# A change to a kernel

A Trainium2 kernel in raw Bass. Each change is traced through the code before it is run; then its result is given, and at the end why.

## The inputs

The reference program's inputs, by name, type and shape:

~~~text
x: float32 [64, 128, 256]
ctx_1024: float32 [64, 128, 256]
g_xattn: float32 [2]
g_ffn: float32 [2]
L0_ffn_w1: float32 [1024, 256]
L0_ffn_conv_w: float32 [1024, 1, 3]
L0_ffn_conv_b: float32 [1024]
L0_ffn_w2: float32 [256, 1024]
L1_xattn_Wq: float32 [256, 256]
L1_xattn_Wk: float32 [256, 256]
L1_xattn_Wv: float32 [256, 256]
L1_ffn_gate_weight: float32 [8, 256]
L1_ffn_e_score_correction_bias: float32 [8]
L1_ffn_gate_proj: float32 [8, 128, 256]
L1_ffn_up_proj: float32 [8, 128, 256]
L1_ffn_down_proj: float32 [8, 256, 128]
~~~

## The kernel

This version passes the check below. Parts that the changes do not touch are left out, as marked.

~~~python
from contextlib import ExitStack
import concourse.bass as bass
from concourse import mybir
F32 = mybir.dt.float32
F16 = mybir.dt.float16
ALU = mybir.AluOpType
ACT = mybir.ActivationFunctionType
AX = mybir.AxisListType
P = 128
TILES = 64
D = 256
DC = D // P
HEADS = 16
DH = D // HEADS
SLOT = 4 * DH
VW = 2 * DH
HG = 4
NG = HEADS // HG
PAIRS = HEADS // 2
UNROLL = 8
HID = 1024
HC = HID // P
GT = 4
# ... lines 24 to 28 left out
WS = 32.0
XS = 64.0
LN_EPS = 1e-5
MAGIC = 12582912.0
def reach(engine, semaphore, value):
    if isinstance(value, int) and value <= 0:
        return
    engine.wait_ge(semaphore, value)
# ... lines 37 to 41 left out
            step(j * period + u, u)
    for i in range(count, count + tail):
        step(i, i % period)
def head_of(g, k):
    return 8 * (g // 2) + 2 * k + g % 2, g % 2
def inside(t, count):
# ... lines 48 to 78 stand in the diff
            pool.wait_ge(const_made, 1)
            nc.gpsimd.affine_select(out=m.ident32[:, :], in_=m.ident32[:, :], pattern=[[-1, P]], compare_op=ALU.is_equal,
                                    fill=0.0, base=0, channel_multiplier=1).then_inc(const_made, 1)
            pool.wait_ge(const_made, 2)
# ... lines 83 to 100 stand in the diff
            def _(sp):
# ... lines 102 to 126 stand in the diff
        hi = ctx.enter_context(nc.sbuf_tensor("proj_hi", [P, 3, DC, D], F16))
        lo = ctx.enter_context(nc.sbuf_tensor("proj_lo", [P, 3, DC, D], F16))
        loaded, hi_ok, lo_ok, turned, copied = (sem(f"proj_{n}") for n in ("loaded", "hi_ok", "lo_ok", "turned", "copied"))
        def start_loads(sp):
            for n, name in enumerate(("L1_xattn_Wq", "L1_xattn_Wk", "L1_xattn_Wv")):
                sp.dma_start(raw[:, n, :, :], io[name].rearrange("(c p) d -> p c d", p=P)).then_inc(loaded, 16)
        deviation_stage(nc, m, sem, "deviation", start_loads)
        block = ctx.enter_context(nc.Block())
        @block.vector
        def _(dve):
            dve.wait_ge(loaded, 48)
            dve.wait_ge(hi_ok, 1)
            nc.vector.scalar_tensor_tensor(out=lo[:], in0=raw[:], scalar=WS, in1=hi[:], op0=ALU.mult, op1=ALU.subtract).then_inc(lo_ok, 1)
            for n in range(4):
                dve.wait_ge(turned, n + 1)
                dst = (w_hi, w_lo)[n // 2][:, n % 2, :]
                nc.vector.tensor_copy(dst, psum[n % 2][:, 0:6 * P]).then_inc(copied, 1)
            dve.wait_ge(copied, 4)
        @block.scalar
        def _(act):
            act.wait_ge(loaded, 48)
            nc.scalar.activation(hi[:], raw[:], ACT.Copy, scale=WS).then_inc(hi_ok, 1)
        @block.gpsimd
        def _(pool):
            make_spread(pool)
        @block.tensor
        def _(pe):
            for n in range(4):
                pe.wait_ge((hi_ok, lo_ok)[n // 2], 1)
                reach(pe, copied, n - 1)
                src = (hi, lo)[n // 2]
                for k in range(6):
                    last = nc.tensor.transpose(psum[n % 2][:, k * P:(k + 1) * P],
                                               src[:, k // 2, k % 2, (n % 2) * P:(n % 2 + 1) * P], m.ident16[:, :])
                last.then_inc(turned, 1)
# ... lines 162 to 165 left out
        def _(sp):
            sp.nop()
def attention_stage(nc, io, m, layer, sem_scope):
    L = layer
    scale = WS if layer else 1.0
    TL, SL, EL, VL = (n + L for n in (1, 2, 3, 4))
    FL, last_lag = VL + 1, VL + 2
    head = UNROLL * (-(-last_lag // UNROLL))
    with ExitStack() as ctx:
        held = []
        ctx.callback(recycle, nc, held)
        def sem(name):
            held.append(nc.alloc_semaphore(f"a{layer}_{name}"))
            return held[-1]
        def sb(name, shape, dt):
            return ctx.enter_context(nc.sbuf_tensor(f"a{layer}_{name}", shape, dt))
        def bank(name, dt=F32):
            return ctx.enter_context(nc.psum_tensor(f"a{layer}_{name}", [P, 2048 // (4 if dt == F32 else 2)], dt))
        def banks(name):
            return ctx.enter_context(nc.psum_tensor(f"a{layer}_{name}", [P, 2 * HG * P], F32))
        if layer:
            turn = q_bank = k_bank = bank("turn", F16)
        else:
            q_bank, k_bank = bank("turn0", F16), bank("turn1", F16)
# ... lines 190 to 192 left out
        def make_spread(pool):
            nc.gpsimd.memset(spread[:], scale * scale).then_inc(spread_made, 1)
            pool.wait_ge(spread_made, 1)
            nc.gpsimd.affine_select(out=spread[:], in_=spread[:], pattern=[[-1, PAIRS], [0, P]],
                                    compare_op=ALU.is_equal, fill=0.0, base=0, channel_multiplier=1).then_inc(spread_made, 1)
            pool.wait_ge(spread_made, 2)
            nc.gpsimd.affine_select(out=spread[:], in_=spread[:], pattern=[[-1, PAIRS], [0, P]],
                                    compare_op=ALU.not_equal, fill=scale * scale, base=-SLOT, channel_multiplier=1).then_inc(spread_made, 1)
            pool.wait_ge(spread_made, 3)
        if layer:
# ... lines 203 to 210 stand in the diff
        else:
            out_t = bank("out_t")
        KR, VR = 2, (4 if layer else UNROLL)
        q_stack = sb("q_stack", [P, 2, HEADS, 4, DH], F16)
        k_stack = sb("k_stack", [P, KR, HEADS, 4, DH], F16)
        q_turned = sb("q_turned", [P, 4, HEADS // 2, P], F16)
        k_turned = sb("k_turned", [P, 4, HEADS // 2, P], F16)
        normed = sb("normed", [P, 2, D], F32)
        v_pad = sb("v_pad", [P, VR, HEADS, VW], F32)
        exp32 = sb("exp32", [P, 2, NG, HG * P], F32)
        out_t_sb = sb("out_t_sb", [P, NG, P], F32)
        maxes = sb("maxes", [P, HEADS], F32)
        neg_max = sb("neg_max", [P, 2, 2, SLOT], F16)
        neg_max_t = sb("neg_max_t", [P, 2, P], F16)
        rsum = sb("rsum", [P, HEADS], F32)
# ... lines 226 to 231 stand in the diff
        q_turn, k_turn, m_turn = sem("q_turn"), sem("k_turn"), sem("m_turn")
        q_copied, k_copied, m_copied = sem("q_copied"), sem("k_copied"), sem("m_copied")
        scores_ok, max_ok, neg_ok = sem("scores_ok"), sem("max_ok"), sem("neg_ok")
        scores_t_ok, exp_ok, v_ok = sem("scores_t_ok"), sem("exp_ok"), sem("v_ok")
        values_ok, evicted, out_ok, rsum_ok, out_read, fin_ok = (sem(n) for n in (
            "values_ok", "evicted", "out_ok", "rsum_ok", "out_read", "fin_ok"))
# ... lines 238 to 259 stand in the diff
                def _(sp):
                    sp.wait_ge(cl_ok, 3 * EXPERTS)
                    load_experts(nc, sp, io, m)
            heads = lambda ap: ap.rearrange("p (h d) -> p h d", h=HEADS)
            twice = lambda ap: ap.rearrange("p (h a d) -> p h a d", h=HEADS, a=1).broadcast_to([P, HEADS, 2, DH])
            block_of = lambda g: 2 * (g % 2) + g // 2
# ... lines 266 to 268 left out
            def _(pe):
# ... lines 270 to 273 left out
                def do_scores(t, u, p):
                    if p == 0:
                        reach(pe, q_copied, t + 1)
                        reach(pe, k_copied, t + 1)
                    reach(pe, max_ok, t * 2 + p)
                    for k in range(HG):
                        for half in range(2):
                            h, _ = head_of(2 * p + half, k)
                            r = SLOT * half
                            last = nc.tensor.matmul(score[:, column(half, k)], q_turned[r:r + SLOT, u % 4, h // 2, :],
                                                    k_turned[r:r + SLOT, u % 4, h // 2, :], start=True, stop=True)
                    last.then_inc(scores_ok, 1)
                def do_scores_t(t, u, p):
# ... lines 287 to 301 left out
                def do_values(t, u):
# ... lines 303 to 313 left out
                    last.then_inc(values_ok, 1)
                def turn_out(t):
                    reach(pe, evicted, t + 1)
                    if not layer:
                        reach(pe, out_read, t)
                    for n in range(NG):
                        last = nc.tensor.transpose(out[:, n * P:(n + 1) * P], out_t_sb[:, n, :], m.ident32[:, :])
                    last.then_inc(out_ok, 1)
                def turn_stack(dst, stack, signal):
                    for n in range(PAIRS):
# ... lines 324 to 329 stand in the diff
                        reach(pe, nl_ok, t + 1)
                        reach(pe, cl_ok, t + 1)
                        reach(pe, k_copied, t - 1)
                        for n in range(4 * DC):
                            last = nc.tensor.transpose(turn[:, n * P:(n + 1) * P],
                                                       split[:, u % 2, n // DC, (n % DC) * P:(n % DC + 1) * P], m.ident16[:, :])
                        last.then_inc(s_turn, 1)
                    def project(dst, first, cols, u, source, signal):
                        for n, (part, w) in enumerate(parts):
                            for c in range(DC):
                                last = nc.tensor.matmul(dst[:, 0:cols], split_t[:, u % 2, (part + source) * DC + c, :],
                                                        w[:, c, first:first + cols], start=(n == 0 and c == 0), stop=(n == 2 and c == DC - 1))
                        last.then_inc(signal, 1)
                def step(i, u):
# ... lines 344 to 361 stand in the diff
                            reach(pe, s_copied, i)
                        elif not layer:
                            reach(pe, q_copied, i - TL)
# ... lines 365 to 392 stand in the diff
            @block.vector
            def _(dve):
                def take_max(t, p):
# ... lines 396 to 401 stand in the diff
                    uT, uS, uE, uF = ((u - lag) % UNROLL for lag in (TL, SL, EL, FL))
                    if run_exps:
                        reach(dve, m_turn, i - (EL - 1))
                        nc.vector.tensor_copy(neg_max_t[:, uE % 2, :], neg_turned).then_inc(m_copied, 1)
                    if run_project:
                        reach(dve, s_turn, i)
                        reach(dve, kv_proj, i - 2)
                        nc.vector.tensor_copy(split_t[:, (u - 1) % 2, :, :], turn[:, :].rearrange("p (n k) -> p n k", k=P)).then_inc(s_copied, 1)
                    if run_scores:
                        reach(dve, neg_ok, i - SL)
                        take_max(i - SL, 0)
                    if run_turn:
                        reach(dve, q_turn, i - (TL - 1))
                        nc.vector.tensor_copy(q_turned[:, uT % 4, :, :], q_bank[:, :].rearrange("p (n k) -> p n k", k=P)).then_inc(q_copied, 1)
                    if layer and inside(i - 2, TILES):
# ... lines 417 to 457 stand in the diff
                        nc.vector.bn_stats(m.stats[:, t, :], m.x[:, t, :])
                run_steps(dve, step, UNROLL, head, TILES, last_lag)
            @block.scalar
            def _(act):
                nc.scalar.preload_act_table(ACT.Exp)
                def do_exp(t, u, p):
                    reach(act, scores_t_ok, t * 2 + (p + 1))
                    if p == 0:
                        reach(act, values_ok, t - 1)
                    nc.scalar.activation(exp32[:, u % 2, 2 * p:2 * p + 2, :], score_t[:, :].rearrange("p (g n) -> p g n", g=2), ACT.Exp,
                                         scale=DH ** -0.5 / (scale * scale)).then_inc(exp_ok, 1)
# ... lines 469 to 481 stand in the diff
                            reach(act, k_turn, i - 1)
                            nc.scalar.activation(k_stack[:, u % KR, :, 0:3:2, :], twice(m.ctx[:, i, :]), ACT.Copy).then_inc(kh_ok, 1)
                    if layer and inside(i - 1, TILES):
# ... lines 485 to 502 stand in the diff
                        nc.scalar.activation(k_stack[:, (u - 1) % 2, :, 0:3:2, :], twice(kv_ps[:, 0:D]), ACT.Relu).then_inc(kh_ok, 1)
                    if inside(i - VL, TILES):
                        t = i - VL
# ... lines 506 to 511 stand in the diff
                def step(i, u):
                    if inside(i, TILES):
                        if layer:
                            reach(pool, ch_ok, i + 1)
                            nc.gpsimd.tensor_tensor(split[:, u % 2, 3, :], m.ctx[:, i, :], split[:, u % 2, 1, :],
                                                    ALU.subtract).then_inc(cl_ok, 1)
                        else:
                            reach(pool, kh_ok, i + 1)
                            nc.gpsimd.tensor_tensor(k_stack[:, u % KR, :, 1, :], heads(m.ctx[:, i, :]), k_stack[:, u % KR, :, 0, :],
                                                    ALU.subtract).then_inc(kl_ok, 1)
                            nc.gpsimd.tensor_tensor(v_pad[:, u % VR, :, 0:DH], heads(m.ctx[:, i, :]),
                                                    gate[:, 0:1, None].broadcast_to([P, HEADS, DH]), ALU.mult).then_inc(v_ok, 1)
                            reach(pool, qh_ok, i + 1)
# ... lines 525 to 530 stand in the diff
                    if inside(i - FL, TILES):
                        t = i - FL
                        reach(pool, out_read, t + 1)
                        nc.gpsimd.tensor_tensor(m.x[:, t, :], m.x[:, t, :], mixed[:, (u - FL) % 2, :], ALU.add).then_inc(fin_ok, 1)
                run_steps(pool, step, UNROLL, head, TILES, last_lag)
def bitnet_stage(nc, io, m):
    lag, head = 3, 4
    with ExitStack() as ctx:
        def sem(name):
            return ctx.enter_context(nc.semaphore(f"b_{name}"))
        def sb(name, shape, dt=F32):
            return ctx.enter_context(nc.sbuf_tensor(f"b_{name}", shape, dt))
        def bank(name, dt=F32):
            return ctx.enter_context(nc.psum_tensor(f"b_{name}", [P, 2048 // (4 if dt == F32 else 2)], dt))
# ... lines 545 to 555 left out
        with ExitStack() as prep:
            raw = [prep.enter_context(nc.sbuf_tensor(f"b_raw{n}", [P, 2048], F32)) for n in range(2)]
# ... lines 558 to 563 left out
            def start_loads(sp):
                sp.dma_start(raw[0][:].rearrange("p (c d) -> p c d", c=HC), io["L0_ffn_w1"].rearrange("(c p) d -> p c d", p=P)).then_inc(w1_in, 16)
                sp.dma_start(raw[1][:].rearrange("p (c d) -> p c d", c=DC), io["L0_ffn_w2"].rearrange("(c p) d -> p c d", p=P)).then_inc(w_in, 16)
                with nc.allow_non_contiguous_dma(reason="small"):
                    sp.dma_start(taps[:], io["L0_ffn_conv_w"].rearrange("(c p) a k -> p c (a k)", p=P)).then_inc(taps_in, 16)
                    sp.dma_start(conv_b[:], io["L0_ffn_conv_b"].rearrange("(c p) -> p c", p=P)).then_inc(taps_in, 16)
            deviation_stage(nc, m, sem, "deviation", start_loads)
# ... lines 571 to 614 left out
        normed = sb("normed", [P, GT, D])
# ... lines 616 to 633 left out
        with nc.Block() as block:
# ... lines 635 to 789 left out
            def _(act):
                nc.scalar.preload_act_table(ACT.Silu)
                def split(j):
# ... lines 793 to 795 left out
                def step(j, u):
                    for c in range(HC + 3):
                        if c < HC and inside(j - 1, GROUPS):
# ... lines 799 to 803 left out
                            nc.scalar.activation(hidden[:, (u - 1) % 2, c, :], hid[c % 2][:, :], ACT.Identity, scale=taps[:, c, 1:2],
                                                 bias=conv_b[:, c:c + 1])
# ... lines 806 to 851 left out
def expert_stage(nc, io, m):
    lag, head = 2, 2
    with ExitStack() as ctx:
        def sem(name):
            return ctx.enter_context(nc.semaphore(f"e_{name}"))
        def sb(name, shape, dt=F32):
            return ctx.enter_context(nc.sbuf_tensor(f"e_{name}", shape, dt))
        def bank(name, dt=F32):
            return ctx.enter_context(nc.psum_tensor(f"e_{name}", [P, 2048 // (4 if dt == F32 else 2)], dt))
# ... lines 861 to 863 left out
        wt = {name: sb(f"{name}_t", [P, 2, DC, EXPERTS * P], F16) for name in ("gate", "up")}
        down_t = sb("down_t", [P, 2, EXPERTS, D], F16)
        router = sb("router", [P, 2, DC, EXPERTS], F16)
        bias = m.router_bias
# ... lines 868 to 871 left out
        with ExitStack() as prep:
            raw, raw_r, loaded = m.expert_raw, m.router_raw, m.expert_loaded
# ... lines 874 to 900 left out
            def _(act):
                for n in range(4):
                    if n < 3:
                        act.wait_ge(loaded[n], 16 if n < 2 else 32)
                        nc.scalar.activation(hi[n][:], raw[n], ACT.Copy, scale=WS).then_inc(hi_made, 1)
                    for c in range(DC if n else 0):
                        act.wait_ge(hi_turned, 2 * (n - 1) + c + 1)
                        dst, blocks = turned_to(n - 1, 0, c)
                        nc.scalar.activation(dst, blocks(turn[c][:, :]), ACT.Copy).then_inc(hi_copied, 1)
                act.wait_ge(hi_copied, 6)
# ... lines 911 to 931 left out
            def _(pe):
                for n in range(3):
                    for part, (made, turned, copied, dst, src) in enumerate((
                            (hi_made, hi_turned, hi_copied, turn, hi), (lo_made, lo_turned, lo_copied, turn_lo, lo))):
                        pe.wait_ge(made, n + 1)
                        for c in range(DC):
                            reach(pe, copied, 2 * n + c - 1)
                            for e in range(EXPERTS):
                                last = nc.tensor.transpose(dst[c][:, e * P:(e + 1) * P], src[n][:, e, c * P:(c + 1) * P], m.ident16[:, :])
                            last.then_inc(turned, 1)
        normed = sb("normed", [P, GT, D])
# ... lines 943 to 963 left out
        with nc.Block() as block:
            @block.sync
            def _(sp):
                view = io["out"].rearrange("b s d -> s b d")
                def step(j, u):
                    if inside(j - 2, GROUPS):
                        t = j - 2
                        reach(sp, fin_ok, t + 1)
                        sp.dma_start(view[:, (t * GT):(t * GT) + GT, :] if isinstance(t, int) else view[:, bass.ds(t * GT, GT), :],
                                     m.x[:, (t * GT):(t * GT) + GT, :] if isinstance(t, int) else m.x[:, bass.ds(t * GT, GT), :]).then_inc(stored, 16)
                run_steps(sp, step, 2, head, GROUPS, lag)
                sp.wait_ge(stored, 16 * GROUPS)
# ... lines 976 to 1049 left out
            def _(dve):
# ... lines 1051 to 1064 left out
                def route(j, piece):
# ... lines 1066 to 1070 left out
                    def ranks(values, count, above, equal, before, rank):
                        theirs = values[:, :, None, :].broadcast_to([P, GT, count, count])
                        own = values[:, :, :, None].broadcast_to([P, GT, count, count])
                        first = before[:, None, :, :].broadcast_to([P, GT, count, count])
# ... lines 1075 to 1132 left out
            def _(act):
                nc.scalar.preload_act_table(ACT.Sigmoid)
                def step(j, u):
# ... lines 1136 to 1139 left out
                    for e in range(EXPERTS):
# ... lines 1141 to 1145 left out
                        if inside(j - 1, GROUPS):
                            reach(act, act3_ok, n + 1)
                            reach(act, down_ok, n - 1)
                            nc.scalar.activation(a_parts[:, e % 2, 0, :], act3[:, e % 2, :], ACT.Copy).then_inc(ahi_ok, 1)
# ... lines 1150 to 1155 left out
            def _(pool):
                def step(j, u):
                    if inside(j, GROUPS):
                        reach(pool, hi_ok, j + 1)
                        nc.gpsimd.tensor_tensor(n_parts[:, 1, :, :], normed[:], n_parts[:, 0, :, :], ALU.subtract).then_inc(lo_ok, 1)
                    for e in range(EXPERTS):
                        if inside(j - 1, GROUPS):
                            reach(pool, ahi_ok, (j - 1) * EXPERTS + (e + 1))
                            nc.gpsimd.tensor_tensor(a_parts[:, e % 2, 1, :], act3[:, e % 2, :], a_parts[:, e % 2, 0, :],
                                                    ALU.subtract).then_inc(alo_ok, 1)
                run_steps(pool, step, 2, head, GROUPS, lag)
def build_program(nc, io):
    with ExitStack() as ctx:
        m = Shared()
        def sb(name, shape, dt=F32):
            return ctx.enter_context(nc.sbuf_tensor(name, shape, dt))
        def sem(name):
            return ctx.enter_context(nc.semaphore(name))
        m.x = sb("x", [P, TILES, D])
        m.gates, m.tanh_gates = sb("gates", [P, 4]), sb("tanh_gates", [P, 4])
        m.ident32, m.ident16 = sb("ident32", [P, P]), sb("ident16", [P, P], F16)
        m.ones32 = sb("ones32", [P, P])
        m.stats = sb("stats", [P, TILES, 6])
        m.mean2 = sb("mean", [P, TILES])
        m.root = sb("root", [P, TILES])
        m.rstd2 = sb("rstd", [P, TILES])
        m.rstd, m.mean = m.rstd2[:, :], m.mean2[:, :]
        m.router_raw, m.router_bias = sb("router_raw", [P, DC, EXPERTS]), sb("router_bias", [P, EXPERTS])
# ... lines 1184 to 1190 stand in the diff
        m.rstd, m.mean = m.rstd2[:, :], m.mean2[:, :]
        attention_stage(nc, io, m, 1, sem)
        deviation_stage(nc, m, sem, "dev3")
        m.rstd, m.mean = (v[:, :].rearrange("p (j k) -> p j k", k=GT) for v in (m.rstd2, m.mean2))
        expert_stage(nc, io, m)
_INS = ["x", "ctx_1024", "g_xattn", "g_ffn", "L0_ffn_w1", "L0_ffn_conv_w", "L0_ffn_conv_b", "L0_ffn_w2",
        "L1_xattn_Wq", "L1_xattn_Wk", "L1_xattn_Wv", "L1_ffn_gate_weight", "L1_ffn_e_score_correction_bias",
        "L1_ffn_gate_proj", "L1_ffn_up_proj", "L1_ffn_down_proj"]
def kernel(**inputs):
# ... lines 1200 to 1204 left out
    arrays, io = {}, {}
    for name in _INS:
        a = np.ascontiguousarray(inputs[name])
        arrays[f"in_{name}"] = a
        io[name] = nc.dram_tensor(f"in_{name}", a.shape, mb.dt.from_np(a.dtype), kind="ExternalInput").ap()
    io["out"] = nc.dram_tensor("out", (TILES, P, D), mb.dt.float32, kind="ExternalOutput").ap()
# ... lines 1211 to 1213 left out
~~~

## The check

Each version is built for the chip and then run in the instruction-level simulator with its race detector on. The run must end, and the outputs must be finite and agree with the reference within bounds. A version can fail by a data race, a semaphore race, a deadlock, NaN or inf, wrong values, a read of memory that it has not written, or a refusal by the build. The simulator fills memory that was never written with NaN and refuses most reads of bytes that still belong to an earlier tile. The race detector takes semaphore waits and drains, with what follows from them, as order. Queue order serves between TensorE's matmuls and transposes, except in the row-tile case below; on another engine it does not order a compute instruction's write after an earlier compute instruction's read, whatever the distance. It also counts as data races, when nothing orders them, two engines on one PSUM bank and 32-partition quadrant, reads included; two matmuls from different row tiles of one tiling mode into one bank and quadrant; and two Pool instructions in which different Q7 cores both read or both write the same 16 partitions, the cores being counted from each operand's start partition. A wait on an engine's compute instruction covers its earlier compute instructions. Most reads of SBUF or PSUM bytes last written under another tensor's name are refused, padding included.

## Change 1, to the kernel above

~~~diff
--- before.py
+++ after.py
@@ -48,31 +48,39 @@
     return not isinstance(t, int) or 0 <= t < count
 class Shared:
     pass
-def load_stage(nc, io, m, sem):
-    chunks = 4
-    per = TILES // chunks
-    x_in = [sem(f"x_loaded{c}") for c in range(chunks)]
-    ctx_in = m.ctx_in = [sem(f"ctx_loaded{c}") for c in range(chunks)]
-    gates_in = sem("gates_loaded")
-    const_made = sem("constants_made")
-    tanh_made = sem("tanh_made")
+X_CUTS = (0, 16, 32, 48, 60, TILES)
+CTX_CUTS = (0, UNROLL, 32, TILES)
+def start_stage(nc, io, m, sem, fill_constants, make_spread):
+    x_in = [sem(f"x_loaded{c}") for c in range(len(X_CUTS) - 1)]
+    m.ctx_in = [sem(f"ctx_loaded{c}") for c in range(len(CTX_CUTS) - 1)]
+    gates_in, tanh_made, const_made = sem("gates_loaded"), sem("tanh_made"), sem("constants_made")
+    counted = sem("x_counted")
+    steps = deviation_signals(sem, "first")
     x_view = io["x"].rearrange("b s d -> s b d")
     ctx_view = io["ctx_1024"].rearrange("b s d -> s b d")
     with nc.Block() as block:
         @block.sync
         def _(sp):
-            for c in range(chunks):
-                sp.dma_start(m.x[:, c * per:(c + 1) * per, :], x_view[:, c * per:(c + 1) * per, :]).then_inc(x_in[c], 16)
-            for c in range(chunks):
-                sp.dma_start(m.ctx[:, c * per:(c + 1) * per, :], ctx_view[:, c * per:(c + 1) * per, :]).then_inc(ctx_in[c], 16)
-            sp.wait_ge(ctx_in[0], 16)
+            def load_x(c):
+                a, b = X_CUTS[c:c + 2]
+                sp.dma_start(m.x[:, a:b, :], x_view[:, a:b, :]).then_inc(x_in[c], 16)
+            def load_ctx(c):
+                a, b = CTX_CUTS[c:c + 2]
+                sp.dma_start(m.ctx[:, a:b, :], ctx_view[:, a:b, :]).then_inc(m.ctx_in[c], 16)
+            for c in range(len(x_in) - 1):
+                load_x(c)
+            load_ctx(0)
+            load_x(len(x_in) - 1)
+            for c in range(1, len(m.ctx_in)):
+                load_ctx(c)
         @block.scalar
         def _(act):
             act.dma_start(m.gates[:, 0:2], io["g_xattn"].rearrange("(a n) -> a n", a=1).broadcast_to([P, 2])).then_inc(gates_in, 16)
             act.dma_start(m.gates[:, 2:4], io["g_ffn"].rearrange("(a n) -> a n", a=1).broadcast_to([P, 2])).then_inc(gates_in, 16)
             act.wait_ge(gates_in, 32)
             nc.scalar.activation(m.tanh_gates[:, :], m.gates[:, :], ACT.Tanh).then_inc(tanh_made, 1)
-            act.wait_ge(tanh_made, 1)
+            nc.scalar.preload_act_table(ACT.Sqrt)
+            deviation_root(nc, act, m, steps)
         @block.gpsimd
         def _(pool):
             nc.gpsimd.memset(m.ident32[:, :], 1.0).then_inc(const_made, 1)
@@ -83,18 +91,42 @@
             nc.gpsimd.tensor_copy(m.ident16[:, :], m.ident32[:, :]).then_inc(const_made, 1)
             nc.gpsimd.memset(m.ones32[:, :], 1.0).then_inc(const_made, 1)
             pool.wait_ge(const_made, 4)
+            make_spread(pool)
         @block.vector
         def _(dve):
-            for c in range(chunks):
+            fill_constants(dve, tanh_made)
+            for c in range(len(x_in)):
                 dve.wait_ge(x_in[c], 16)
-                with dve.Fori(c * per // UNROLL, (c + 1) * per // UNROLL) as j:
-                    for u in range(UNROLL):
-                        nc.vector.bn_stats(m.stats[:, j * UNROLL + u, :], m.x[:, j * UNROLL + u, :])
+                for t in range(X_CUTS[c], X_CUTS[c + 1]):
+                    last = nc.vector.bn_stats(m.stats[:, t, :], m.x[:, t, :])
+            last.then_inc(counted, 1)
+            dve.wait_ge(counted, 1)
+            deviation_chain(nc, dve, m, steps)
+def deviation_signals(sem, name):
+    steps = Shared()
+    steps.joined, steps.biased, steps.rooted, steps.inverted = (sem(f"{name}_{n}") for n in ("joined", "biased", "rooted", "inverted"))
+    return steps
+def deviation_chain(nc, dve, m, steps):
+    even_mean, even_dev, odd_mean, odd_dev = (m.stats[:, :, k] for k in (1, 2, 4, 5))
+    nc.vector.tensor_tensor(m.mean2[:, :], even_mean, odd_mean, ALU.add).then_inc(steps.joined, 1)
+    nc.vector.tensor_tensor(m.root[:, :], even_mean, odd_mean, ALU.subtract).then_inc(steps.joined, 1)
+    nc.vector.tensor_tensor(m.rstd2[:, :], even_dev, odd_dev, ALU.add).then_inc(steps.joined, 1)
+    dve.wait_ge(steps.joined, 3)
+    nc.vector.tensor_scalar(m.mean2[:, :], m.mean2[:, :], 0.5, None, ALU.mult).then_inc(steps.joined, 1)
+    nc.vector.scalar_tensor_tensor(out=m.root[:, :], in0=m.root[:, :], scalar=D / 4.0, in1=m.root[:, :],
+                                   op0=ALU.mult, op1=ALU.mult).then_inc(steps.joined, 1)
+    dve.wait_ge(steps.joined, 5)
+    nc.vector.tensor_tensor(m.rstd2[:, :], m.rstd2[:, :], m.root[:, :], ALU.add).then_inc(steps.joined, 1)
+    dve.wait_ge(steps.joined, 6)
+    nc.vector.tensor_scalar(m.rstd2[:, :], m.rstd2[:, :], 1.0 / D, LN_EPS, ALU.mult, ALU.add).then_inc(steps.biased, 1)
+    dve.wait_ge(steps.rooted, 1)
+    nc.vector.reciprocal(m.rstd2[:, :], m.root[:, :]).then_inc(steps.inverted, 1)
+    dve.wait_ge(steps.inverted, 1)
+def deviation_root(nc, act, m, steps):
+    act.wait_ge(steps.biased, 1)
+    nc.scalar.activation(m.root[:, :], m.rstd2[:, :], ACT.Sqrt).then_inc(steps.rooted, 1)
 def deviation_stage(nc, m, sem, name, start_loads=None):
-    joined = sem(f"{name}_joined")
-    biased = sem(f"{name}_biased")
-    rooted = sem(f"{name}_rooted")
-    inverted = sem(f"{name}_inverted")
+    steps = deviation_signals(sem, name)
     with nc.Block() as block:
         if start_loads is not None:
             @block.sync
@@ -102,25 +134,10 @@
                 start_loads(sp)
         @block.vector
         def _(dve):
-            even_mean, even_dev, odd_mean, odd_dev = (m.stats[:, :, k] for k in (1, 2, 4, 5))
-            nc.vector.tensor_tensor(m.mean2[:, :], even_mean, odd_mean, ALU.add).then_inc(joined, 1)
-            nc.vector.tensor_tensor(m.root[:, :], even_mean, odd_mean, ALU.subtract).then_inc(joined, 1)
-            nc.vector.tensor_tensor(m.rstd2[:, :], even_dev, odd_dev, ALU.add).then_inc(joined, 1)
-            dve.wait_ge(joined, 3)
-            nc.vector.tensor_scalar(m.mean2[:, :], m.mean2[:, :], 0.5, None, ALU.mult).then_inc(joined, 1)
-            nc.vector.scalar_tensor_tensor(out=m.root[:, :], in0=m.root[:, :], scalar=D / 4.0, in1=m.root[:, :],
-                                           op0=ALU.mult, op1=ALU.mult).then_inc(joined, 1)
-            dve.wait_ge(joined, 5)
-            nc.vector.tensor_tensor(m.rstd2[:, :], m.rstd2[:, :], m.root[:, :], ALU.add).then_inc(joined, 1)
-            dve.wait_ge(joined, 6)
-            nc.vector.tensor_scalar(m.rstd2[:, :], m.rstd2[:, :], 1.0 / D, LN_EPS, ALU.mult, ALU.add).then_inc(biased, 1)
-            dve.wait_ge(rooted, 1)
-            nc.vector.reciprocal(m.rstd2[:, :], m.root[:, :]).then_inc(inverted, 1)
-            dve.wait_ge(inverted, 1)
+            deviation_chain(nc, dve, m, steps)
         @block.scalar
         def _(act):
-            act.wait_ge(biased, 1)
-            nc.scalar.activation(m.root[:, :], m.rstd2[:, :], ACT.Sqrt).then_inc(rooted, 1)
+            deviation_root(nc, act, m, steps)
 def projection_weights(nc, io, m, w_hi, w_lo, psum, make_spread, sem):
     with ExitStack() as ctx:
         raw = ctx.enter_context(nc.sbuf_tensor("proj_raw", [P, 3, DC, D], F32))
@@ -203,8 +220,6 @@
             w_hi, w_lo = sb("w_hi", [P, DC, 3 * D], F16), sb("w_lo", [P, DC, 3 * D], F16)
             halves = [score[:, n * HG * P:(n + 1) * HG * P].bitcast(F16) for n in range(2)]
             projection_weights(nc, io, m, w_hi, w_lo, halves, make_spread, sem)
-        else:
-            deviation_stage(nc, m, sem, "deviation")
         out = bank("out")
         if layer:
             q_ps, kv_ps, out_t = bank("q_ps"), bank("kv_ps"), out
@@ -226,6 +241,8 @@
         mixed = sb("mixed", [P, 2, D], F32)
         gate = sb("gate", [P, 1], F32)
         if layer:
+            sign, shift = sb("sign", [P, 1], F32), sb("shift", [P, TILES], F32)
+        if layer:
             split = sb("split", [P, 2, 4, D], F16)
             split_t = sb("split_t", [P, 2, 4 * DC, P], F16)
         made, nf_ok, qh_ok, ql_ok, kh_ok, kl_ok = (sem(n) for n in ("made", "nf_ok", "qh_ok", "ql_ok", "kh_ok", "kl_ok"))
@@ -238,22 +255,34 @@
         if layer:
             nh_ok, nl_ok, ch_ok, cl_ok = sem("nh_ok"), sem("nl_ok"), sem("ch_ok"), sem("cl_ok")
             s_turn, s_copied, q_proj, kv_proj = sem("s_turn"), sem("s_copied"), sem("q_proj"), sem("kv_proj")
-        with nc.Block() as block:
-            @block.vector
-            def _(dve):
-                nc.vector.memset(q_stack[:, :, :, 3, :], 0.0).then_inc(made, 1)
-                nc.vector.memset(neg_max[:], 0.0).then_inc(made, 1)
-                nc.vector.memset(k_stack[:, :, :, 3, :], 0.0).then_inc(made, 1)
-                nc.vector.memset(v_pad[:], 0.0).then_inc(made, 1)
-                dve.wait_ge(made, 4)
-                nc.vector.memset(k_stack[:, :, :, 3, 0:1], 1.0).then_inc(made, 1)
-                nc.vector.memset(v_pad[:, :, :, DH:DH + 1], 1.0).then_inc(made, 1)
-                nc.vector.tensor_scalar(gate[:], m.tanh_gates[:, layer:layer + 1], 1.0 / scale, None, ALU.mult).then_inc(made, 1)
-                dve.wait_ge(made, 7)
-            if not layer:
-                @block.gpsimd
-                def _(pool):
-                    make_spread(pool)
+        def fill_constants(dve, tanh_made=None):
+            nc.vector.memset(q_stack[:, :, :, 3, :], 0.0).then_inc(made, 1)
+            nc.vector.memset(neg_max[:], 0.0).then_inc(made, 1)
+            nc.vector.memset(k_stack[:, :, :, 3, :], 0.0).then_inc(made, 1)
+            nc.vector.memset(v_pad[:], 0.0).then_inc(made, 1)
+            dve.wait_ge(made, 4)
+            nc.vector.memset(k_stack[:, :, :, 3, 0:1], 1.0).then_inc(made, 1)
+            nc.vector.memset(v_pad[:, :, :, DH:DH + 1], 1.0).then_inc(made, 1)
+            if tanh_made is not None:
+                dve.wait_ge(tanh_made, 1)
+            nc.vector.tensor_scalar(gate[:], m.tanh_gates[:, layer:layer + 1], 1.0 / scale, None, ALU.mult).then_inc(made, 1)
+            dve.wait_ge(made, 7)
+            if layer:
+                nc.vector.scalar_tensor_tensor(out=shift[:], in0=m.mean, scalar=-1.0, in1=m.rstd, op0=ALU.mult, op1=ALU.mult).then_inc(made, 1)
+                nc.vector.tensor_scalar(sign[:], gate[:], 0.0, 2.0, ALU.is_ge, ALU.mult).then_inc(made, 1)
+                dve.wait_ge(made, 9)
+                nc.vector.tensor_scalar(sign[:], sign[:], 1.0, None, ALU.subtract).then_inc(made, 1)
+                dve.wait_ge(made, 10)
+                nc.vector.tensor_tensor(gate[:], gate[:], sign[:], ALU.mult).then_inc(made, 1)
+                nc.vector.tensor_scalar(v_pad[:, :, :, DH:DH + 1], v_pad[:, :, :, DH:DH + 1], sign[:, 0:1], None, ALU.mult).then_inc(made, 1)
+                dve.wait_ge(made, 12)
+        if layer:
+            with nc.Block() as block:
+                @block.vector
+                def _(dve):
+                    fill_constants(dve)
+        else:
+            start_stage(nc, io, m, sem_scope, fill_constants, make_spread)
         with nc.Block() as block:
             if layer:
                 @block.sync
@@ -324,6 +353,13 @@
                         last = nc.tensor.transpose(dst[:, n * P:(n + 1) * P], stack[:, 2 * n:2 * n + 2, :, :].rearrange("p h a d -> p (h a d)"),
                                                    m.ident16[:, :])
                     last.then_inc(signal, 1)
+                def turn_k(t, u):
+                    reach(pe, kl_ok, t + 1)
+                    if layer:
+                        reach(pe, q_copied, t + 1)
+                    else:
+                        reach(pe, k_copied, t)
+                    turn_stack(k_bank, k_stack[:, u % KR, :, :, :], k_turn)
                 if layer:
                     parts = ((0, w_hi), (0, w_lo), (2, w_hi))
                     def turn_split(t, u):
@@ -344,18 +380,20 @@
                     run_turn, run_scores, run_exps, run_values, run_out = (inside(i - lag, TILES) for lag in (TL, SL, EL, VL, FL))
                     run_project = layer and inside(i - 1, TILES)
                     uT, uS, uE, uV = ((u - lag) % UNROLL for lag in (TL, SL, EL, VL))
+                    if run_scores:
+                        do_scores(i - SL, uS, 0)
                     if run_exps:
                         if layer and inside(i - 2, TILES):
                             reach(pe, ql_ok, i - 1)
                         turn_maxima(i - EL, uE)
                     if run_project:
                         turn_split(i - 1, (u - 1) % UNROLL)
-                    if run_scores:
-                        do_scores(i - SL, uS, 0)
+                    if run_exps:
+                        do_scores_t(i - EL, uE, 0)
                     if layer and run_out:
                         turn_out(i - FL)
-                    if run_exps:
-                        do_scores_t(i - EL, uE, 0)
+                    if run_turn and not layer:
+                        turn_k(i - TL, uT)
                     if run_turn:
                         reach(pe, ql_ok, i - (TL - 1))
                         if run_project:
@@ -365,28 +403,24 @@
                             if run_exps:
                                 reach(pe, m_copied, i - (EL - 1))
                         turn_stack(q_bank, q_stack[:, uT % 2, :, :, :], q_turn)
-                    if run_scores:
-                        do_scores(i - SL, uS, 1)
-                    if not layer and run_out:
-                        turn_out(i - FL)
                     if run_project:
                         reach(pe, s_copied, i)
                         reach(pe, ql_ok, i - 1)
                         if run_exps:
                             reach(pe, m_copied, i - (EL - 1))
                         project(q_ps, 0, D, (u - 1) % UNROLL, 0, q_proj)
-                    if run_turn:
-                        reach(pe, kl_ok, i - (TL - 1))
-                        if layer:
-                            reach(pe, q_copied, i - (TL - 1))
-                        else:
-                            reach(pe, k_copied, i - TL)
-                        turn_stack(k_bank, k_stack[:, uT % KR, :, :, :], k_turn)
+                    if run_scores:
+                        do_scores(i - SL, uS, 1)
+                    if run_exps:
+                        do_scores_t(i - EL, uE, 1)
+                    if run_turn and layer:
+                        turn_k(i - TL, uT)
+                    if not layer and run_out:
+                        turn_out(i - FL)
                     if run_project:
                         reach(pe, v_ok, i - 1)
+                        reach(pe, kl_ok, i - 1)
                         project(kv_ps, D, 2 * D, (u - 1) % UNROLL, 1, kv_proj)
-                    if run_exps:
-                        do_scores_t(i - EL, uE, 1)
                     if run_values:
                         do_values(i - VL, uV)
                 run_steps(pe, step, UNROLL, head, TILES, last_lag)
@@ -396,6 +430,16 @@
                     reach(dve, scores_ok, t * 2 + (p + 1))
                     nc.vector.tensor_reduce(maxes[:, p * PAIRS:(p + 1) * PAIRS], score[:, :].rearrange("p (h k) -> p h k", k=P),
                                             AX.X, ALU.max).then_inc(max_ok, 1)
+                def divide(t, u):
+                    reach(dve, out_ok, t + 1)
+                    sums = out[:, :].rearrange("p (n d) -> p n d", d=VW)
+                    nc.vector.reciprocal(rsum[:, :], sums[:, :, DH]).then_inc(rsum_ok, 1)
+                    reach(dve, rsum_ok, t + 1)
+                    reach(dve, fin_ok, t - 1)
+                    nc.vector.tensor_tensor(mixed[:, u % 2, :].rearrange("p (n r d) -> p r n d", r=2, d=DH),
+                                            out[:, :].rearrange("p (r n d) -> p r n d", r=2, d=VW)[:, :, :, 0:DH],
+                                            rsum[:, :].rearrange("p (r n) -> p r n", r=2)[:, :, :, None].broadcast_to([P, 2, PAIRS, DH]),
+                                            ALU.mult).then_inc(out_read, 1)
                 def step(i, u):
                     run_front, run_project = inside(i, TILES), layer and inside(i - 1, TILES)
                     run_turn, run_scores, run_exps, run_fin = (inside(i - lag, TILES) for lag in (TL, SL, EL, FL))
@@ -417,41 +461,25 @@
                         reach(dve, kh_ok, i - 1)
                         nc.vector.scalar_tensor_tensor(out=k_stack[:, (u - 2) % 2, :, 1, :], in0=heads(kv_ps[:, 0:D]), scalar=0.0,
                                                        in1=k_stack[:, (u - 2) % 2, :, 0, :], op0=ALU.max, op1=ALU.subtract).then_inc(kl_ok, 1)
-                        reach(dve, values_ok, i - 5)
-                        nc.vector.tensor_scalar(v_pad[:, (u - 2) % VR, :, 0:DH], heads(kv_ps[:, D:2 * D]), 0.0, gate[:, 0:1],
-                                                ALU.max, ALU.mult).then_inc(v_ok, 1)
-                    if run_fin:
-                        t = i - FL
-                        reach(dve, out_ok, t + 1)
-                        sums = out[:, :].rearrange("p (n d) -> p n d", d=VW)
-                        nc.vector.reciprocal(rsum[:, :], sums[:, :, DH]).then_inc(rsum_ok, 1)
-                    if run_front:
-                        if layer:
-                            reach(dve, nh_ok, i - 1)
-                            reach(dve, nl_ok, i - 1)
-                        else:
-                            reach(dve, qh_ok, i - 1)
-                            reach(dve, ql_ok, i - 1)
+                    if not layer and run_front:
+                        reach(dve, qh_ok, i - 1)
+                        reach(dve, ql_ok, i - 1)
                         nc.vector.tensor_scalar(normed[:, u % 2, :], m.x[:, i, :], m.mean[:, bass.ds(i, 1)], m.rstd[:, bass.ds(i, 1)],
                                                 ALU.subtract, ALU.mult).then_inc(nf_ok, 1)
-                    if run_fin:
-                        reach(dve, rsum_ok, t + 1)
-                        reach(dve, fin_ok, t - 1)
-                        nc.vector.tensor_tensor(mixed[:, uF % 2, :].rearrange("p (n r d) -> p r n d", r=2, d=DH),
-                                                out[:, :].rearrange("p (r n d) -> p r n d", r=2, d=VW)[:, :, :, 0:DH],
-                                                rsum[:, :].rearrange("p (r n) -> p r n", r=2)[:, :, :, None].broadcast_to([P, 2, PAIRS, DH]),
-                                                ALU.mult).then_inc(out_read, 1)
+                    if layer and run_fin:
+                        divide(i - FL, uF)
                     if run_scores:
                         take_max(i - SL, 1)
+                        reach(dve, max_ok, (i - SL) * 2 + 2)
+                        nc.vector.tensor_scalar(neg_max[:, uS % 2, :, 0:PAIRS].rearrange("p r (a k) -> p r a k", k=HG),
+                                                maxes[:, :].rearrange("p (a r k) -> p r a k", r=2, k=HG), -1.0 / (scale * scale), None,
+                                                ALU.mult).then_inc(neg_ok, 1)
                     if run_project:
                         reach(dve, qh_ok, i)
                         nc.vector.scalar_tensor_tensor(out=q_stack[:, (u - 1) % 2, :, 2, :], in0=heads(q_ps[:, 0:D]), scalar=0.0,
                                                        in1=q_stack[:, (u - 1) % 2, :, 0, :], op0=ALU.max, op1=ALU.subtract).then_inc(ql_ok, 1)
-                    if run_scores:
-                        reach(dve, max_ok, (i - SL) * 2 + 2)
-                        nc.vector.tensor_scalar(neg_max[:, uS % 2, :, 0:PAIRS].rearrange("p r (a k) -> p r a k", k=HG),
-                                                maxes[:, :].rearrange("p (a r k) -> p r a k", r=2, k=HG), -1.0 / (scale * scale), None,
-                                                ALU.mult).then_inc(neg_ok, 1)
+                    if not layer and run_fin:
+                        divide(i - FL, uF)
                     if inside(i - last_lag, TILES):
                         t = i - last_lag
                         reach(dve, fin_ok, t + 1)
@@ -469,13 +497,16 @@
                 def step(i, u):
                     run_exps = inside(i - EL, TILES)
                     uE = (u - EL) % UNROLL
-                    if not layer and isinstance(i, int) and i == head - 1:
-                        for loaded in m.ctx_in[1:]:
+                    if not layer and isinstance(i, int) and i in (0, head - 1):
+                        for loaded in m.ctx_in[1:] if i else m.ctx_in[:1]:
                             act.wait_ge(loaded, 16)
                     if run_exps:
                         do_exp(i - EL, uE, 0)
                     if inside(i, TILES):
                         if layer:
+                            reach(act, nl_ok, i - 1)
+                            nc.scalar.activation(normed[:, u % 2, :], m.x[:, i, :], ACT.Identity, scale=m.rstd[:, bass.ds(i, 1)],
+                                                 bias=shift[:, bass.ds(i, 1)]).then_inc(nf_ok, 1)
                             reach(act, s_turn, i - 1)
                             nc.scalar.activation(split[:, u % 2, 1, :], m.ctx[:, i, :], ACT.Copy).then_inc(ch_ok, 1)
                         else:
@@ -485,18 +516,17 @@
                         reach(act, q_proj, i)
                         reach(act, q_turn, i - 2)
                         nc.scalar.activation(q_stack[:, (u - 1) % 2, :, 0:2, :], twice(q_ps[:, 0:D]), ACT.Relu).then_inc(qh_ok, 1)
-                    if layer and inside(i, TILES):
-                        reach(act, nf_ok, i + 1)
-                        nc.scalar.activation(split[:, u % 2, 0, :], normed[:, u % 2, :], ACT.Copy).then_inc(nh_ok, 1)
-                    if run_exps:
+                    if run_exps and layer:
+                        do_exp(i - EL, uE, 1)
+                    if inside(i - TL, TILES):
+                        reach(act, k_turn, i - (TL - 1))
+                        nc.scalar.activation(k_turned[:, (u - TL) % 4, :, :], k_bank[:, :].rearrange("p (n k) -> p n k", k=P), ACT.Copy).then_inc(k_copied, 1)
+                    if run_exps and not layer:
                         do_exp(i - EL, uE, 1)
                     if not layer and inside(i, TILES):
                         reach(act, nf_ok, i + 1)
                         reach(act, q_turn, i - 1)
                         nc.scalar.activation(q_stack[:, u % 2, :, 0:2, :], twice(normed[:, u % 2, :]), ACT.Copy).then_inc(qh_ok, 1)
-                    if inside(i - TL, TILES):
-                        reach(act, k_turn, i - (TL - 1))
-                        nc.scalar.activation(k_turned[:, (u - TL) % 4, :, :], k_bank[:, :].rearrange("p (n k) -> p n k", k=P), ACT.Copy).then_inc(k_copied, 1)
                     if layer and inside(i - 1, TILES):
                         reach(act, kv_proj, i)
                         reach(act, k_turn, i - 2)
@@ -506,6 +536,9 @@
                         reach(act, values_ok, t + 1)
                         reach(act, out_ok, t)
                         nc.scalar.activation(out_t_sb[:].rearrange("p n k -> p (n k)"), out_t[:, :], ACT.Copy).then_inc(evicted, 1)
+                    if layer and inside(i - 1, TILES):
+                        nc.scalar.activation(v_pad[:, (u - 1) % VR, :, 0:DH], heads(kv_ps[:, D:2 * D]), ACT.Relu,
+                                             scale=gate[:, 0:1]).then_inc(v_ok, 1)
                 run_steps(act, step, UNROLL, head, TILES, last_lag)
             @block.gpsimd
             def _(pool):
@@ -525,6 +558,9 @@
                             nc.gpsimd.tensor_tensor(q_stack[:, u % 2, :, 2, :], heads(normed[:, u % 2, :]), q_stack[:, u % 2, :, 0, :],
                                                     ALU.subtract).then_inc(ql_ok, 1)
                     if layer and inside(i, TILES):
+                        reach(pool, nf_ok, i + 1)
+                        nc.gpsimd.tensor_tensor(split[:, u % 2, 0, :], normed[:, u % 2, :], m.ones32[:, 0:1].broadcast_to([P, D]),
+                                                ALU.mult).then_inc(nh_ok, 1)
                         reach(pool, nh_ok, i + 1)
                         nc.gpsimd.tensor_tensor(split[:, u % 2, 2, :], normed[:, u % 2, :], split[:, u % 2, 0, :],
                                                 ALU.subtract).then_inc(nl_ok, 1)
@@ -1184,7 +1220,6 @@
         m.ctx = sb("ctx", [P, TILES, D])
         m.expert_raw = [m.ctx[:, n * EXPERTS:(n + 1) * EXPERTS, :] for n in range(3)]
         m.expert_loaded = [sem(f"expert_loaded{n}") for n in range(4)]
-        load_stage(nc, io, m, sem)
         attention_stage(nc, io, m, 0, sem)
         m.rstd, m.mean = (v[:, :].rearrange("p (j k) -> p j k", k=GT) for v in (m.rstd2, m.mean2))
         bitnet_stage(nc, io, m)
~~~

### Trace

1. Hunks in order.
- `load_stage` becomes `start_stage`: x loads in cuts 0/16/32/48/60/64, ctx in cuts 0/8/32/64. SP's wait on `ctx_in[0]` goes. ACT runs `deviation_root`, Pool runs `make_spread`, DVE runs `fill_constants`, unrolled `bn_stats`, `counted` and `deviation_chain`.
- `deviation_stage` is refactored with the same text, and layer 0's call is removed.
- Layer 1 gains `sign` and `shift`. `fill_constants` folds the sign into `gate` and into the ones column of `v_pad`.
- PE: `turn_k` is factored out, the step is reordered, and `reach(pe, kl_ok, i - 1)` is added before the kv projection.
- DVE: `divide` is factored out; layer 1's `normed` and `v_pad` writes leave DVE; `neg_max` moves earlier.
- ACT: ctx waits, layer 1 `normed`, the `k_turned` copy moved, the `v_pad` Relu added.
- Pool: writes `split[..0..]` and increments `nh_ok`.

2. Start stage. Is `tanh_gates` ready for `gate`? `dve.wait_ge(tanh_made, 1)` precedes the read. `bn_stats` of each cut follows `dve.wait_ge(x_in[c], 16)`, with one semaphore per DMA. `counted` rides on the last `bn_stats` and covers the earlier ones before the chain reads `m.stats`. ACT's write of `m.root` waits on `biased`, which follows the DVE's last read of `root` (joined 6).

3. ctx loads. At i=0 ACT waits `ctx_in[0]`, tiles 0..7. For layer 0, last_lag = 6 and head = 8, so i=7 waits the other two chunks before tile 8. Pool reads `m.ctx[:, i]` after `kh_ok ≥ i+1`, which follows from ACT's waits. Covered.

4. `fill_constants`, layer 1. Increments: 7, then shift and sign give 9, the subtract 10, gate and `v_pad` 12, matching the waits. `m.mean` and `m.rstd` are reset to [P,64] before layer 1 and written in `projection_weights`' deviation block. Values: g' = |g|, so Relu(|g|·v) = |g|·relu(v). The sum column holds s, so out = |g|·Σ / (s·Σ) = g·(...). Correct for either sign.

5. `normed` on ACT, layer 1. It computes x·rstd − mean·rstd. The earlier readers of slot u%2 are both Pool instructions of tile i−2. `nl_ok ≥ i−1` is the later one and covers the earlier. Pool's write of `split[:, u%2, 0]` must follow PE's `turn_split(i−2)`. ACT waits `s_turn ≥ i−1` after the `normed` write, so `nf_ok` does not carry that wait. Pool's earlier `reach(pool, ch_ok, i + 1)` in the same step does, since the `ch_ok` instruction follows that wait. PE's `nl_ok ≥ t+1` covers the write.

6. New `v_pad` Relu on ACT, tile i−1, VR = 4, VL = 5. It reads `kv_ps` after `reach(act, kv_proj, i)`. Slot (u−1)%4 last held tile i−5, read by `do_values(i−5)` in PE step i. ACT's `reach(act, values_ok, t + 1)` with t = i−5 stands just before, so values_ok ≥ i−4. At i=5 tile 4 overwrites slot 0 after values_ok ≥ 1. At i=64 tile 63 waits values_ok ≥ 60. PE's `project(kv_ps)` in step i needs `v_ok ≥ i−1`, made in ACT step i−1, so no cycle arises. The wait of `do_values` on `v_ok` is among the lines left out.

7. Bank `kv_ps` is one 2 KiB bank: k in columns 0:256, v in 256:512. The Trainium skill, "PSUM — Partial Sum Buffer", says two engines on one bank and quadrant collide, reads against reads included, even on disjoint columns. Before the change ACT read k of tile t and DVE read both parts after `kh_ok`, so they were ordered. Now ACT step i reads `kv_ps[:, 0:D]` (tile i−1, raising `kh_ok` to i), then `kv_ps[:, D:2 * D]`. DVE step i+1 reads `heads(kv_ps[:, 0:D])` after `reach(dve, kh_ok, i)`. Is that DVE read ordered against ACT's v read?

8. v read before DVE read? DVE must have seen an ACT instruction at or after the v Relu of step i. Its waits in step i+1 up to that point:
- `m_turn ≥ i−2`: `turn_maxima` in PE step i+1. Before it PE waits `q_copied`, `k_copied`, `max_ok`, `ql_ok ≥ i`. `k_copied ≥ i−1` is the ACT copy of step i, earlier than the v read. `ql_ok ≥ i` is DVE step i, after `qh_ok ≥ i`, also earlier in ACT step i.
- `s_turn ≥ i+1`: `turn_split(i)` waits `nl_ok`, `cl_ok ≥ i+1`, which go back to ACT's `nf_ok` and `ch_ok` at the start of step i, and `k_copied ≥ i−1`.
- `scores_ok` for p=0: issued first in PE step i+1.
- `q_turn ≥ i`: `turn_stack(q_bank)` in PE step i+1, preceded by `do_scores_t(…, 0)` and `turn_out(i−5)`. `turn_out` waits `evicted ≥ i−4`, the eviction in ACT step i, one instruction before the v Relu. It does not cover it.
- `do_scores_t`'s body is left out. A wait there for `score_t` reuse at p=0 concerns tile i−4, whose exps are issued in ACT step i ahead of the v read.
PE's `reach(pe, v_ok, i)` comes at the end of step i+1, after all of these. No printed wait orders the v read first.

9. DVE read before v read? The v Relu of step i follows `kv_proj ≥ i`, `k_turn ≥ i−2`, `values_ok ≥ i−4`, `out_ok ≥ i−5`, all from PE step i or earlier. `kl_ok ≥ i` is first waited on in PE step i+1. Nothing orders it this way either. First trip, i=1: ACT writes `k_stack`, `kh_ok` = 1, and goes directly to the v read, as no eviction exists yet. DVE step 2 waits `s_turn ≥ 2`, `q_turn ≥ 1`, `kh_ok ≥ 1` and reads the same bank on all four quadrants. `q_turn ≥ 1` needs `ql_ok ≥ 1` and `s_copied ≥ 2`, both from DVE. The two reads of `kv_ps` are unordered for tile 0 and for every later tile.

10. Remaining places. PE's overwrite of `kv_ps` is covered by `v_ok ≥ i−1` and the new `kl_ok ≥ i−1`. Layer 0's earlier `turn_k` waits `kl_ok` from step i−1 and `k_copied ≥ t`; ACT's copy waits `k_turn ≥ i`, reached after `do_scores_t(…,0)`, which `do_exp(…,0)` needs first, so the order is consistent. `score` bank: `do_scores(p=1)` waits the p=0 max, which DVE reaches after `m_turn` and `s_turn`, both earlier in PE's step. Layer 0's `divide` at the step's end waits `out_ok` from the same PE step, and the next `turn_out` waits `out_read ≥ t`. Space: the removed layer 0 deviation call allocated no tensors, and `sign` plus `shift` add about 260 bytes per partition; the total cannot be formed.

11. Weighing. The start stage, layer 0's reordering and the sign folding close on printed waits, though unseen PE bodies leave some room for an earlier fault. The fault that the printed lines establish is the ACT read of `kv_ps[:, D:2 * D]` against the DVE read of `kv_ps[:, 0:D]`, with no semaphore path in either direction, from tile 0 of layer 1. The run should stop there with a PSUM bank conflict reported as a data race.

Verdict before the run: it fails with a data race (chance of passing: 7 in 100).

### Result

The version failed with a data race.

~~~text
PsumBankConflict: PSUM bank conflict (core 0): DVE READ(a1_kv_ps) and the earlier Activation READ(a1_kv_ps) both use PSUM bank 7, partitions 0-31, and nothing orders them: the earlier instruction is Activation instruction #846 and engine DVE is only synchronized with Activation instructions through #845.
Prior Instruction I-8428 : ACT Activation out=[dt.float32@a1_v_pad_set:[[2048, 128], [32, 16], [1, 16]]] in=[dt.float32@a1_kv_ps_set+256:[[512, 128], [1, 256]], 0, dt.float32@a1_gate_set:[[1, 128], [1, 1]], 0] func=ActivationFunctionType.Relu  update:S[a1_v_ok]++1
Current Instruction I-7850 : DVE TensorScalarPtr wait:S[a1_kh_ok]>=1 out=[dt.float16@a1_k_stack_set+16:[[2048, 128], [64, 16], [1, 16]]] in=[dt.float32@a1_kv_ps_set:[[512, 128], [1, 256]], 0, dt.float16@a1_k_stack_set:[[2048, 128], [64, 16], [1, 16]]] op0=AluOpType.max reverse0=False op1=AluOpType.subtract reverse1=False apply_transpose=False is_tensor_scalar_addr=False is_scalar_tensor_tensor=True is_tensor_tensor_scan=False negate_second_output=False  update:S[a1_kl_ok]++1
~~~

## Trying a fix

Steps 7 to 9 of the trace found this fault. Activation instruction #846 is the `v_pad` Relu of tile 0, while the `a1_kh_ok` wait at 1 synchronizes DVE only through #845, the `k_stack` Relu on the same bank 7.

~~~diff
--- before.py
+++ after.py
@@ -460,4 +460,5 @@
                     if layer and inside(i - 2, TILES):
                         reach(dve, kh_ok, i - 1)
+                        reach(dve, v_ok, i - 1)
                         nc.vector.scalar_tensor_tensor(out=k_stack[:, (u - 2) % 2, :, 1, :], in0=heads(kv_ps[:, 0:D]), scalar=0.0,
                                                        in1=k_stack[:, (u - 2) % 2, :, 0, :], op0=ALU.max, op1=ALU.subtract).then_inc(kl_ok, 1)
~~~

In DVE step i, `v_ok` at i - 1 names the v Relu of tile i - 2, issued in ACT step i - 1, so both reads of `kv_ps` become ordered. The wait adds no tensor. That Relu's printed waits need only PE step i - 1, which precedes the `q_turn` already awaited, so no cycle appears. The main risk is a fault in later layer 1 steps, which the stopped run never reached. Chance of passing: 84 in 100.

The patched version passed the check.

The run confirms that DVE's k read now follows the v Relu of the same tile and that no second fault follows in the simulator; the patched version was not run on a chip. It is a cure. DVE's read no longer overlaps ACT's v read. The eviction ahead of that Relu already preceded DVE's read without the patch, through the `evicted` wait of `turn_out` and DVE's `q_turn` wait. `reach(dve, kh_ok, i - 1)` stays but is redundant, since the later ACT increment covers the earlier one.

## Why change 1 failed

The Trainium skill, "PSUM — Partial Sum Buffer", gives the rule: two engines on one bank and quadrant at the same time collide, even read against read on disjoint columns. It measures status 1004 and mostly wrong read data, so an overlap would harm a chip too. In the passing kernel the `kh_ok` wait sufficed: ACT's only read of `kv_ps` raised it, and DVE read the v columns itself.

The trace in hindsight. Steps 7 to 9 decided it. Step 8's list of DVE's waits leaves out `kv_proj ≥ i−1`, from PE step i−1, and DVE's own `neg_ok`; neither changes its conclusion. Steps 6, 8 and 10 rested partly on left-out lines: the `do_values` wait, the bodies of `do_scores_t` and `turn_maxima`, and the space total. The message concerns tile 0, which DVE reads in step 2, while `do_scores_t` and `turn_maxima` first run in PE step 4 of layer 1. The reported fault therefore does not rest on their bodies, and the message does not settle them for later tiles. The pass of the patched version clears step 11's doubt about unseen PE bodies, in the simulator only. The trace named no second fault.

To carry over. When a PSUM read moves to another engine, list every engine that reads or writes that bank in the same 32-partition quadrant, whatever the columns, and check that semaphore waits and drains, with what follows from them, directly or through other engines, order the accesses of each two engines one way or the other. A wait on an earlier instruction of an engine does not cover that engine's later access.
